# A change to a kernel

A Trainium2 kernel in raw Bass. Each change is traced through the code before it is run; then its result is given, and at the end why.

## The inputs

The reference program's inputs, by name, type and shape:

~~~text
x: float32 [6250, 256]
src: int32 [100000]
dst: int32 [100000]
L0_gnn_W_self: float32 [256, 256]
L0_gnn_W_neigh: float32 [256, 256]
L0_gnn_b: float32 [256]
L0_ffn_gamma: float32 [256]
L0_ffn_beta: float32 [256]
L0_ffn_Wr: float32 [256, 8]
L0_ffn_br: float32 [8]
L0_ffn_W1: float32 [8, 256, 512]
L0_ffn_b1: float32 [8, 512]
L0_ffn_W2: float32 [8, 512, 256]
L0_ffn_b2: float32 [8, 256]
~~~

## The kernel

This version passes the check below. Parts that the changes do not touch are left out, as marked.

~~~python
import math
from contextlib import ExitStack
import concourse.bass as bass
from concourse import mybir
P = 128
F32 = mybir.dt.float32
I32 = mybir.dt.int32
U32 = mybir.dt.uint32
ALU = mybir.AluOpType
ACT = mybir.ActivationFunctionType
AX = mybir.AxisListType
EPS = 1e-5
GT = 4
GS = 4
ROWS_AHEAD = 2
LC = 7
CHUNKS = (3, *[LC] * 6, 4)
AHEAD = 5
XF = 3
XP = 6
XR = 9
XW = 3
XY = 6
CONSTS = 16
EMPTY = 18
SHARE = 17 * P
RAW = 6
DENSE_BLOCKS = (0, 3, 6, 9, 18, 27, 47)
DENSE_GAP = (1.25, 2.3)
MERGE_CLAIMS = ((28, 12), (32, 16), (36, 20), (40, 24), (44, 28))
LAST_CLAIM = 40
MERGES_BESIDE = (3, 3, 3, 2, 2, 2, 2, 2)
TILES_BEHIND = 2
MERGE_BUFFERS = 15
MERGE_SEMS = 4
STAGE_BUFFERS = 3
FIRST_LIST = 8
LIST_STEP = 4
FINISH_GAP = (3.45, 3.18)
TILE_GAP = 1.75
BLOCK_STEPS = {"turn": (0, 0), "copy": (1, 0), "product": (2, 1), "x1": (3, 1), "root": (3, 1), "normal": (4, 2),
# ... lines 42 to 44 left out
TILE_STEPS = {"turn": (0, 0), "copy": (1, 0), "hidden": (2, 1), "bias": (3, 1), "gelu": (3, 1), "result": (4, 2),
              "weigh": (5, 2), "store": (7, 4), "add": (9, 5)}
DENSE_STEPS = {"hidden": (0, 0), "bias": (1, 0), "gelu": (1, 0), "result": (2, 1), "sum": (3, 1)}
def plan(NB, NG, NE):
    done_at = []
    for n in range(NB - 1):
        g = int((NG * GT * P * math.sqrt((NB - 1 - n) / NB) - 1024) // (GT * P))
        done_at.append(NG - 1 - max(g, 0))
    done_at.append(NG - 1)
# ... lines 54 to 113 left out
def build(nc, x, src, dst, w_self, w_neigh, b_gnn, gamma, beta, w_r, b_r, w1, b1, w2, b2, out):
    NP, D = x.shape
    NB = NP // P
    NT = src.shape[1]
    NG = NT // GT
    DK = D // P
    NE, _, H = w1.shape
    HK = H // P
    R = D + 1
    NJ_ALL = (2 * NP + NE * (P - 1)) // P
    CAP = 3 * SHARE
    FILLS = NE * SHARE // (2 * P)
    first_of = [sum(CHUNKS[:c]) for c in range(len(CHUNKS) + 1)]
    LC_N = len(CHUNKS)
    assert CAP >= NP + P and NE * SHARE % (2 * P) == 0
    assert first_of[-1] == NB and NG % GS == 0 and NJ_ALL <= P and DK == 2 and NE == 8
    done_at, block_at, dense_at, lists, tile_at, list_of, order, merges = plan(NB, NG, NE)
    NJ = len(list_of)
    EARLY = NE * len(DENSE_BLOCKS)
    UNITS = EARLY + NJ
    STAGE_MERGES = len([at for n, tiles, at in merges if at is not None])
# ... lines 135 to 146 left out
    DENSE = max(block_at["router"][NB - 1], tile_at["hidden"][-1] + 1)
    END = max(tile_at["add"][-1] + 1, DENSE + NE + 1)
    table = nc.dram_tensor("feature_table", [NP, D], F32, kind="Internal").ap()
    expert_out = nc.dram_tensor("expert_out", [NE * CAP + EMPTY * P, D], F32, kind="Internal").ap()
    rows_tab = nc.dram_tensor("expert_rows", [NE * CAP + EMPTY * P, R], F32, kind="Internal").ap()
    def load_values(engine, row, most, **check):
        return nc.values_load_multi_w_load_instructions(row, engines=[engine], min_val=0, max_val=most, **check)[1]
    unchecked = {"skip_runtime_bounds_check_because": "worked out on the chip from node numbers, within these bounds"}
    with ExitStack() as ctx:
        def sb(name, shape, dt=F32):
            return ctx.enter_context(nc.sbuf_tensor(name, shape, dt))
        def sem(name):
            return ctx.enter_context(nc.semaphore(name))
        bank = [ctx.enter_context(nc.psum_tensor(f"bank{i}", [P, 512], F32)) for i in range(8)]
# ... lines 161 to 169 left out
        agg = sb("agg", [P, NB + 1, D + 1])
        ring = sb("ring", [P, GS * GT, D + 1])
        onehot = sb("onehot", [P, GS, GT, P])
        onehot_flat = onehot[:, :, :, :].rearrange("p a b c -> p (a b c)")
        sums_again = onehot_flat[:, GT * P:GT * P + D]
        ws_sb = sb("ws_sb", [P, DK, D])
        wn_sb = sb("wn_sb", [P, DK, D])
# ... lines 177 to 196 left out
        empty_row = sb("empty_row", [P, R])
        src_sb = sb("src_sb", [P, NT], I32)
        dst_i = sb("dst_i", [P, NT], I32)
        inside = sb("inside", [P, NT])
# ... lines 201 to 243 left out
        tile_0 = sb("tile_0", [1, NE + 1])
        tile_d = sb("tile_d", [1, NE])
        reach = sb("reach", [1, NJ_ALL, NE])
        list_f = sb("list_f", [1, 2, NJ_ALL])
        list_i = sb("list_i", [1, NJ_ALL, 2], I32)
        end_i = sb("end_i", [1, NE], I32)
        spread = [sb(f"spread{c}", [P, NE]) for c in range(2)]
        two_shares = sb("two_shares", [P, 2])
        dense_t = dst_i[:, 0:DK * P].bitcast(F32).rearrange("p (k t) -> p k t", k=DK)
        assert 2 * D + DK * P <= NT
        pair = [sb(f"pair{k}", [P, 2 * D]) for k in range(STAGE_BUFFERS - 1)]
        ring_flat = ring[:, :, :].rearrange("p a b -> p (a b)")
        merge_b = [dst_i[:, DK * P:DK * P + 2 * D].bitcast(F32), *(m[:, :] for m in pair)]
        merge_b += [ring_flat[:, k * 2 * D:(k + 1) * 2 * D] for k in range(GS * GT * (D + 1) // (2 * D))]
        merge_b += [onehot_flat[:, k * 2 * D:(k + 1) * 2 * D] for k in range(MERGE_BUFFERS - len(merge_b))]
        again_b = merge_b[0]
        snap = sb("snap", [1, len(MERGE_CLAIMS) + 1, NE])
        first_pass = sb("first_pass", [1, NE])
        late = sb("late", [1, len(MERGE_CLAIMS) + 4])
        row = [sb(f"row{s}", [P, R]) for s in range(XR)]
        row_t = [sb(f"row_t{s}", [P, DK, P]) for s in range(2)]
        in_scratch = NT // D
        y_out = [inside[:, s * D:(s + 1) * D] for s in range(in_scratch)] + [sb(f"y_out{s}", [P, D]) for s in range(in_scratch, XY)]
        small_in, dst_in, src_in, w2_in = (sem(n) for n in ("small_in", "dst_in", "src_in", "w2_in"))
        x_in = [sem(f"x_in{c}") for c in range(LC_N)]
        consts, agg_zero, ring_ones = (sem(n) for n in ("consts", "agg_zero", "ring_ones"))
        var_ready, root_ready, stats_ready, feat_ready = (sem(n) for n in ("var_ready", "root_ready", "stats_ready", "feat_ready"))
        table_out = sem("table_out")
        trash_out = sem("trash_out")
        base_ready, base_bc, miss_sum, miss_bc, miss_ready = (
            sem(n) for n in ("base_ready", "base_bc", "miss_sum", "miss_bc", "miss_ready"))
        chain = sem("chain")
        gathered = [sem(f"gathered{q}") for q in range(GS)]
        hot_ready, summed, added = (sem(n) for n in ("hot_ready", "summed", "added"))
        m_idx, m_gathered, m_hot, m_sum, m_add, edges_done = (
            sem(n) for n in ("m_idx", "m_gathered", "m_hot", "m_sum", "m_add", "edges_done"))
        gate_pe, gate_act, gate_dve, gate_pool, gate_sp = (sem(f"gate_{n}") for n in ("pe", "act", "dve", "pool", "sp"))
        class Pass:
            def __init__(self, name, planned):
                self.planned = planned
                def one(n):
                    return sem(f"{name}_{n}")
                def ring_of(n, depth):
                    return [sem(f"{name}_{n}{s}") for s in range(depth if planned else 1)]
                self.sums_set = one("sums_set")
                self.sums_turned = one("sums_turned")
                self.sums_copied = one("sums_copied")
                self.produced = one("produced")
                self.x1_set = one("x1_set")
                self.moments = one("moments")
                self.root = one("root")
                self.normal = one("normal")
                self.second = one("second")
                self.normal_turned = one("normal_turned")
                self.normal_copied = one("normal_copied")
                self.routed = one("routed")
                self.lead_set = one("lead_set")
                self.shared = one("shared")
                self.chosen = one("chosen")
                self.placed = one("placed")
                self.acc_set = one("acc_set")
                self.rows_set = one("rows_set")
                self.counted = one("counted")
                self.listed = one("listed")
                self.ends_out = one("ends_out")
# ... lines 309 to 327 left out
            def nth(self, n):
                return rank[n] if self.planned else n
            def unit(self, j):
                return unit_of_tile[j] if self.planned else j
            def slot(self, n, depth):
                return n % depth if self.planned else 0
            def use(self, n, depth):
                return n // depth + 1 if self.planned else n + 1
            def freed(self, n, depth):
                return max(n - depth + 1, 0) if self.planned else n
        main, again = Pass("p", True), Pass("r", False)
        d_hidden, d_biased, d_gelu, d_result, d_sum, d_share, d_out = (
            sem(n) for n in ("d_hidden", "d_biased", "d_gelu", "d_result", "d_sum", "d_share", "d_out"))
        halved, merged = sem("halved"), sem("merged")
        taken = [sem(f"taken{k}") for k in range(MERGE_SEMS)]
        assert len(x_in) >= STAGE_BUFFERS and len(merges) - STAGE_MERGES <= MERGE_BUFFERS + STAGE_BUFFERS
        LAST = NB - 1
        block = ctx.enter_context(nc.Block())
        def group_row(t, i):
            if GS <= t < RAW:
                return rows[2 * (t - GS) + i // 2][:, i % 2, :]
            return ring[:, (t if t < GS else t - RAW + GS) % GS * GT + i, :]
        def nodes(t, b):
            return t[bass.ds(b * P, P), :]
        def blocks_in(t, step, ahead=0):
            return [n for n in range(NB) if block_at[step][n] - ahead == t]
        def routed_in(t, step):
            return [n for n in blocks_in(t, step) if n < LAST and n not in DENSE_BLOCKS]
        def tiles_in(t, step, ahead=0):
            return [j for j in range(NJ) if tile_at[step][j] - ahead == t]
        def early_in(t, step, ahead=0):
            return [u for u in range(EARLY) if dense_at[step][u] - ahead == t]
        def merges_in(t, ahead=0):
            return [i for i in range(STAGE_MERGES) if merges[i][2] - ahead == t]
        def merges_beside(e):
            return range(STAGE_MERGES + sum(MERGES_BESIDE[:e]), min(STAGE_MERGES + sum(MERGES_BESIDE[:e + 1]), len(merges)))
        def tiles_put(hold, S, count):
            if S.planned:
                for k in range(2):
                    hold(S.y_put[k], 16 * ((count + 1 - k) // 2))
            else:
                hold(S.y_put[0], 16 * count)
        def x1_of(S, n):
            return agg[:, NB - 1 - n, 0:D] if S.planned else agg[:, bass.ds(n, 1), 0:D].rearrange("p o d -> p (o d)")
        def slots_at(S, n):
            return slots_of[:, NB - 1 - n, :] if S.planned else slot_1[:, :]
        def dense_in(t):
            return [e for e in range(NE) if DENSE + e == t]
        list_at = {n: c for c, (n, upto_n) in enumerate(lists)}
        @block.sync
        def _(sp):
            def hold(s, v):
                if isinstance(v, int) and v == 0:
                    return
                sp.wait_ge(s, v)
                if not isinstance(v, int):
                    sp.sem_inc(gate_sp, 1)
            sp.dma_start(dst_i[:, :], dst).then_inc(dst_in, 16)
            x_v, table_v = (t.rearrange("(b p) d -> p b d", p=P) for t in (x, table))
            sp.dma_start(src_sb[:, :], src).then_inc(src_in, 16)
            for c in range(0, LC_N, 2):
                s = slice(first_of[c], first_of[c + 1])
# ... lines 390 to 404 left out
            def load_nodes(S, n, b):
                s = S.slot(n, XF)
                hold(S.x1_set, S.freed(n, XF))
                sp.dma_start(xf[s][:, :], nodes(x, b)).then_inc(S.node_in[s], 16)
                sp.dma_start(ff[s][:, :], nodes(table, b)).then_inc(S.node_in[s], 16)
            def store_merged(i):
                k = merge_buffer[i]
                sp.wait_ge(merged, i + 1)
                sp.dma_start(nodes(out, NB - 1 - merges[i][0]), merge_b[k][:, 0:D]).then_inc(x_in[k] if k < STAGE_BUFFERS else d_out, 16)
            def all_placed(S, n):
                if S.planned:
                    for m in range(max(rank[n] - XP + 1, 0), rank[n] + 1):
                        sp.wait_ge(S.scattered[m % XP], 32 * (m // XP + 1))
                else:
                    sp.wait_ge(S.scattered[0], 32 * (n + 1))
            def close_lists(S, n_lists):
                sp.wait_ge(S.listed, n_lists)
                for e0 in range(0, NE, 4):
                    ends = load_values(mybir.EngineType.SP, end_i[0:1, e0:e0 + 4], NE * CAP - P, **unchecked)
                    for end in ends:
                        sp.dma_start(rows_tab[bass.ds(end, P), :], empty_row[:, :]).then_inc(S.ends_out, 16)
                sp.wait_ge(S.ends_out, 16 * NE)
            def load_early_w1(u):
                w = unit_of_dense[u] % XW
                hold(main.hidden, main.freed(unit_of_dense[u], XW))
                sp.dma_start(w1_of[w], w1[u % NE, :, :].rearrange("(k p) h -> p k h", p=P)).then_inc(main.w1_in[w], 16)
            def store_dense(d):
                sp.wait_ge(d_sum, 2 * NE * (d + 1))
                sp.dma_start(nodes(out, NB - 1 - DENSE_BLOCKS[d]), x1_of(main, DENSE_BLOCKS[d])).then_inc(d_out, 16)
            def load_rows(S, j):
                s = S.slot(j, XR)
                hold(S.y_set, S.freed(j, XR))
                at, = load_values(mybir.EngineType.SP, list_i[0:1, bass.ds(j, 1), 1], NE * CAP + (EMPTY - 1) * P, **unchecked)
                sp.dma_start(row[s][:, :], rows_tab[bass.ds(at, P), :]).then_inc(S.row_in[s], 16)
            def load_w1_of(S, j):
                w = S.slot(S.unit(j), XW)
                hold(S.hidden, S.freed(S.unit(j), XW))
                e, = load_values(mybir.EngineType.SP, list_i[0:1, bass.ds(j, 1), 0], NE - 1, **unchecked)
                sp.dma_start(w1_of[w], w1[bass.ds(e, 1), :, :].rearrange("o (k p) h -> p (o k) h", p=P)).then_inc(S.w1_in[w], 16)
            def store_rows(S, j):
                if S.planned:
                    tiles_put(hold, S, max(j - 1, 0))
                else:
                    hold(S.y_put[0], 16 * j)
                hold(S.y_set, j + 1)
                if S.planned and j == 0:
                    sp.wait_ge(trash_out, 16 * (FILLS + EMPTY + 1))
                at, = load_values(mybir.EngineType.SP, list_i[0:1, bass.ds(j, 1), 1], NE * CAP + (EMPTY - 1) * P, **unchecked)
                sp.dma_start(expert_out[bass.ds(at, P), :], y_out[S.slot(j, XY)][:, :]).then_inc(S.y_put[S.slot(j, 2)], 16)
            load_nodes(main, 0, NB - 1)
            seen = -1
# ... lines 456 to 526 left out
                def merge_again(n):
                    hold(merged, n + (len(merges) + 1))
                    sp.dma_start(nodes(out, n), again_b[:, 0:D]).then_inc(edges_done, 16)
                    hold(edges_done, n * 16 + 17)
# ... lines 531 to 534 left out
        def _(pool):
            def hold(s, v):
                if isinstance(v, int) and v == 0:
                    return
                pool.wait_ge(s, v)
                if not isinstance(v, int):
                    pool.sem_inc(gate_pool, 1)
            precise = {"allow_small_or_imprecise_dtypes": True}
            pool.memset(ones[:, :], 1.0).then_inc(consts, 1)
            pool.iota(iota[:, :], [[1, P]], base=0, channel_multiplier=0, **precise).then_inc(consts, 1)
            pool.iota(iota_p[:, :], [[0, 1]], base=0, channel_multiplier=1, **precise).then_inc(consts, 1)
            pool.iota(caps[:, :], [[SHARE, NE + 1]], base=0, channel_multiplier=0, **precise).then_inc(consts, 1)
            pool.iota(rows_128[:, :], [[P, P]], base=0, channel_multiplier=0, **precise).then_inc(consts, 1)
            pool.memset(half[:, :], 0.5).then_inc(consts, 1)
            pool.memset(signs[:, 0:1], 0.5).then_inc(consts, 1)
            pool.memset(signs[:, 1:2], -0.5).then_inc(consts, 1)
            pool.memset(eps_1[:, :], EPS).then_inc(consts, 1)
            pool.memset(eps_2[:, :], EPS * EPS).then_inc(consts, 1)
            pool.memset(empty_row[:, :], 0.0).then_inc(consts, 1)
            pool.memset(placed_so_far[:, :], 0.0).then_inc(consts, 1)
            pool.memset(handed[:, :], 0.0).then_inc(consts, 1)
            pool.memset(upto[:, :], 0.0).then_inc(consts, 1)
            pool.wait_ge(consts, 1)
            pool.affine_select(out=ident[:, :], in_=ones[:, :], compare_op=ALU.is_equal, fill=0.0,
                               base=0, pattern=[[-1, P]], channel_multiplier=1).then_inc(consts, 1)
            pool.affine_select(out=upper[:, :], in_=ones[:, :], compare_op=ALU.is_gt, fill=0.0,
                               base=0, pattern=[[1, P]], channel_multiplier=-1).then_inc(consts, 1)
            pool.memset(ring[:, :, D:D + 1], 1.0).then_inc(ring_ones, 1)
            for s in range(2 * (RAW - GS)):
                pool.memset(rows[s][:, :, D:D + 1], 1.0).then_inc(ring_ones, 1)
            def clear(lo, hi):
                for b in range(lo, hi):
                    pool.memset(agg[:, b, :], 0.0).then_inc(agg_zero, 1)
            def gather(t):
                g, q = NG - 1 - t, t % GS
                if t >= RAW:
                    pool.wait_ge(summed, (t - ROWS_AHEAD if t - GS >= RAW else t - RAW) + 1)
                if t >= GS:
                    pool.wait_ge(gathered[q], 16 * GT * (t // GS))
                for i in range(GT):
                    k = g * GT + i
                    pool.indirect_dma_start(group_row(t, i)[:, 0:D], None, x if t < RAW else table,
                                            bass.IndirectOffsetOnAxis(src_sb[:, k:k + 1], 0)).then_inc(gathered[q], 16)
            def scatter_rows(S, n):
                s = S.slot(S.nth(n), XP)
                hold(S.second, S.nth(n) + 1)
                hold(S.rows_set, S.nth(n) + 1)
                for c in range(2):
                    pool.indirect_dma_start(rows_tab, bass.IndirectOffsetOnAxis(slots_at(S, n)[:, c:c + 1], 0),
                                            rows[s][:, c, :], None).then_inc(S.scattered[s], 16)
            def take_rows(i):
                n, tiles, at = merges[i]
                k = merge_buffer[i]
                if k >= STAGE_BUFFERS:
                    pool.wait_ge(summed, NG)
                else:
                    pool.wait_ge(x_in[k], 16 * (merge_use[i] + 1))
                pool.wait_ge(taken[i % MERGE_SEMS], 32 * (i // MERGE_SEMS))
                tiles_put(hold, main, tiles)
                for c in range(2):
                    pool.indirect_dma_start(merge_b[k][:, c * D:(c + 1) * D], None, expert_out[0:NE * SHARE, :],
                                            bass.IndirectOffsetOnAxis(slots_at(main, n)[:, c:c + 1], 0)).then_inc(taken[i % MERGE_SEMS], 16)
            cleared = NB + 1 - (LC_N - 2) * LC
            clear(0, cleared)
            pool.wait_ge(src_in, 16)
            pool.wait_ge(ring_ones, 1 + 2 * (RAW - GS))
            for c in range(LC_N - 2):
                if c < RAW:
                    gather(c)
                pool.wait_ge(stats_ready, c + 2)
                clear(cleared + c * LC, cleared + (c + 1) * LC)
            pool.wait_ge(table_out, 16 * LC_N)
            for t in range(END):
                if RAW <= t < NG:
                    gather(t)
                for n in routed_in(t, "scatter"):
# ... lines 611 to 617 left out
            with pool.If(n_miss > 0):
                pool.wait_ge(dst_in, 32)
                pool.memset(ring[:, 0, D:D + 1], 1.0).then_inc(ring_ones, 1)
                with pool.Fori(0, NT) as t:
                    pool.wait_ge(m_sum, NB * t + 1)
                    pool.tensor_copy(idx[:, 0:1], src_sb[:, bass.ds(t, 1)]).then_inc(m_idx, 1)
                    pool.wait_ge(m_idx, t + 1)
                    pool.sem_inc(gate_pool, 1)
                    pool.indirect_dma_start(ring[:, 0, 0:D], None, table,
                                            bass.IndirectOffsetOnAxis(idx[:, 0:1], 0)).then_inc(m_gathered, 16)
                scatter_rows(again, 0)
                with pool.Fori(1, NB) as n:
                    scatter_rows(again, n)
                pool.wait_ge(again.y_put[0], 16 * NJ_ALL)
                def take_again(n):
                    hold(edges_done, n * 16 + 1)
                    pool.tensor_copy(slot_2[:, :], slots_of[:, bass.ds(NB - 1 - n, 1), :].rearrange("p o c -> p (o c)")).then_inc(m_idx, 1)
                    hold(m_idx, n + (NT + 1))
                    for c in range(2):
                        pool.indirect_dma_start(again_b[:, c * D:(c + 1) * D], None, expert_out,
                                                bass.IndirectOffsetOnAxis(slot_2[:, c:c + 1], 0)).then_inc(m_gathered, 16)
                take_again(0)
                with pool.Fori(1, NB) as n:
                    take_again(n)
        @block.scalar
        def _(act):
            def hold(s, v):
                if isinstance(v, int) and v == 0:
                    return
                act.wait_ge(s, v)
                if not isinstance(v, int):
                    act.sem_inc(gate_act, 1)
# ... lines 650 to 654 left out
            def root_of(c):
                lo, hi = first_of[c], first_of[c + 1]
                act.wait_ge(var_ready, c + 1)
                act.activation(rstd[:, lo:hi], mv[:, lo:hi, 1], ACT.Sqrt, bias=eps_1[:, 0:1]).then_inc(root_ready, 1)
            def raw_root_of(t):
                lo, hi = t * GT, (t + 1) * GT
                act.wait_ge(var_ready, LC_N + t + 1)
                act.activation(rstd[:, lo:hi], mv[:, lo:hi, 1], ACT.Sqrt, bias=eps_1[:, 0:1]).then_inc(root_ready, 1)
            def raw_normal(t):
                act.wait_ge(stats_ready, LC_N + t + 1)
                for i in range(t * GT, (t + 1) * GT):
                    r = group_row(t, i - t * GT)[:, 0:D]
                    last = act.activation(r, r, ACT.Identity, bias=nmr[:, i:i + 1], scale=rstd[:, i:i + 1])
                last.then_inc(feat_ready, 1)
# ... lines 669 to 685 left out
            raw_normal(3)
            for t in range(4, RAW):
                raw_root_of(t)
                raw_normal(t)
            def copy_sums(S, n):
                hold(S.produced, S.freed(n, 2))
                hold(S.sums_turned, n + 1)
                act.copy(sums_t[S.slot(n, 2)][:, :, :], sums_b[:, :].rearrange("p (k t) -> p k t", k=2 * DK)).then_inc(S.sums_copied, 1)
            def root(S, n):
                s = S.slot(n, 2)
                hold(S.moments, n + 1)
                act.activation(nscale[s][:, :], nmv[s][:, 1:2], ACT.Sqrt, bias=eps_2[:, 0:1], scale=1.0 + EPS).then_inc(S.root, 1)
            def second_row(S, n):
                s = S.slot(S.nth(n), XP)
                hold(S.normal, n + 1)
                act.copy(rows[s][:, 1, 0:D], rows[s][:, 0, 0:D]).then_inc(S.second, 1)
# ... lines 702 to 715 left out
            def shares(S, n):
                s = S.slot(n, 2)
                hold(S.lead_set, n + 1)
                act.activation(share[s][:, :], lead[s][:, :], ACT.Tanh, scale=0.5).then_inc(S.shared, 1)
            def copy_row(S, j):
                s = S.slot(j, 2)
                if not S.planned or j >= 2:
                    hold(S.hidden, unit_of_tile[j - 2] + 1 if S.planned else j)
                hold(S.row_turned, j + 1)
                for k in range(DK):
                    last = act.activation(row_t[s][:, k, :], turned_b[:, k * P:(k + 1) * P], ACT.Identity,
                                          bias=gb_sb[:, 1, k:k + 1], scale=gb_sb[:, 0, k:k + 1])
                last.then_inc(S.row_copied, 1)
            def gelu(S, u):
                s = S.slot(u, 2)
                hold(S.biased, u + 1)
                act.activation(hid[s], hid[s], ACT.Gelu).then_inc(S.gelu, 1)
            def load_w1(e):
                w = (UNITS + e) % XW
                act.dma_start(w1_of[w], w1[e, :, :].rearrange("(k p) h -> p k h", p=P)).then_inc(main.w1_in[w], 16)
            def w1_behind(u):
                if u >= UNITS - XW:
                    act.wait_ge(main.hidden, u + 1)
                    load_w1(u + XW - UNITS)
            def dense_gelu(e):
                act.wait_ge(d_biased, e + 1)
                act.activation(hid[e % 2], hid[e % 2], ACT.Gelu).then_inc(d_gelu, 1)
                if e + XW < NE:
                    act.wait_ge(d_hidden, e + 1)
                    load_w1(e + XW)
# ... lines 746 to 774 left out
                def finish_again(n):
                    copy_sums(again, n)
                    root(again, n)
                    second_row(again, n)
                    copy_normal(again, n)
                    shares(again, n)
                def tile_again(j):
                    copy_row(again, j)
                    gelu(again, j)
                finish_again(0)
                with act.Fori(1, NB) as n:
                    finish_again(n)
                tile_again(0)
                with act.Fori(1, NJ_ALL) as j:
                    tile_again(j)
        @block.tensor
        def _(pe):
            def hold(s, v):
                if isinstance(v, int) and v == 0:
                    return
                pe.wait_ge(s, v)
                if not isinstance(v, int):
                    pe.sem_inc(gate_pe, 1)
            pe.sem_inc(m_sum, 1)
            pe.wait_ge(consts, CONSTS)
            pe.wait_ge(base_ready, 1)
            pe.matmul(product_b[:, 0:NG], ones[0:1, :], base_f, start=True, stop=True).then_inc(base_bc, 1)
            pe.wait_ge(ring_ones, 1 + 2 * (RAW - GS))
            def turn(to, rows_of):
                for k in range(DK):
                    last = pe.transpose(to[:, k * P:(k + 1) * P], rows_of[:, k * P:(k + 1) * P], ident[:, :])
                return last
            def group(t):
                q = t % GS
                pe.wait_ge(hot_ready, t + 1)
                if t < RAW:
                    pe.wait_ge(feat_ready, NB + t + 1)
                pe.wait_ge(gathered[q], 16 * GT * (t // GS + 1))
                if t >= 2:
                    pe.wait_ge(added, t - 1)
                for i in range(GT):
                    last = pe.matmul(bank[t % 2][:, 0:D + 1], onehot[:, q, i, :], group_row(t, i),
                                     start=(i == 0), stop=(i == GT - 1))
                last.then_inc(summed, 1)
            issued = {"sums": 0, "normal": 0, "product": 0, "router": 0, "count": 0}
            def turn_sums(S, n, b):
                s = S.slot(n, XF)
                hold(S.normal_copied, issued["normal"] if S.planned else n)
                issued["sums"] += 1
                hold(S.node_in[s], 32 * S.use(n, XF))
                hold(S.sums_copied, S.freed(n, 1))
                if S.planned:
                    pe.wait_ge(added, max(done_at[n] + 1, block_at["turn"][n] - 1))
                    turn(sums_b[:, 0:D], agg[:, b, 0:D])
                else:
                    hold(S.sums_set, n + 1)
                    turn(sums_b[:, 0:D], sums_again)
                turn(sums_b[:, D:2 * D], ff[s]).then_inc(S.sums_turned, 1)
            def product(S, n):
                t = sums_t[S.slot(n, 2)]
                hold(S.sums_copied, n + 1)
                hold(S.x1_set, S.freed(n, 1))
                hold(S.c_choose, max(5 * issued["router"] - 4, 0) if S.planned else 5 * n)
                issued["product"] += 1
                if S.planned and n == 0:
                    pe.wait_ge(small_in, 16 * 7)
                for k in range(DK):
                    pe.matmul(product_b[:, D:2 * D], t[:, k, :], wn_sb[:, k, :], start=(k == 0), stop=(k == DK - 1))
                for k in range(DK):
                    last = pe.matmul(product_b[:, 0:D], t[:, DK + k, :], ws_sb[:, k, :], start=(k == 0), stop=(k == DK - 1))
                last.then_inc(S.produced, 1)
            def turn_normal(S, n):
                hold(S.normal, n + 1)
                hold(S.sums_copied, issued["sums"] if S.planned else n + 1)
                issued["normal"] += 1
                turn(sums_b, rows[S.slot(S.nth(n), XP)][:, 0, :]).then_inc(S.normal_turned, 1)
            def router(S, n):
                hold(S.normal_copied, n + 1)
                hold(S.x1_set, issued["product"] if S.planned else n + 1)
                issued["router"] += 1
                t = dense_t if S.planned and n in DENSE_BLOCKS else normal_t[S.slot(n, 2)]
                for k in range(DK):
                    last = pe.matmul(product_b[:, 0:NE], t[:, k, :], wr_sb[:, k, :],
                                     start=(k == 0), stop=(k == DK - 1))
                last.then_inc(S.routed, 1)
            def place(S, n):
                hold(S.chosen, n + 1)
                hold(S.acc_set, S.freed(S.nth(n), 1))
                if S.planned:
                    hold(S.c_list, max(20 * issued["count"] - 19, 0))
                pe.matmul(small_b[:, D + 16:D + 16 + NE], upper[:, :], both[S.slot(n, 2)][:, :], start=True, stop=False)
                pe.matmul(small_b[:, D + 16:D + 16 + NE], ones[:, :], placed_so_far[:, :], start=False, stop=True).then_inc(S.placed, 1)
            def count(S, c, n):
                pe.wait_ge(S.acc_set, S.nth(n) + 1)
                if c:
                    pe.wait_ge(S.listed, c)
                issued["count"] += 1
                pe.matmul(small_b[0:1, D + 32:D + 32 + NE], ones[:, 0:1], placed_so_far[:, :], start=True, stop=True).then_inc(S.counted, 1)
            def turn_row(S, j):
                hold(S.row_in[S.slot(j, XR)], 16 * S.use(j, XR))
                hold(S.row_copied, S.freed(j, 1))
                turn(turned_b, row[S.slot(j, XR)]).then_inc(S.row_turned, 1)
            def hidden(S, u, turned):
                w = S.slot(u, XW)
                hold(S.w1_in[w], 16 * S.use(u, XW))
                hold(S.biased, S.freed(u, 1))
                for c in range(HK):
                    for k in range(DK):
                        last = pe.matmul(hidden_b[:, c * P:(c + 1) * P], w1_of[w][:, k, c * P:(c + 1) * P],
                                         turned[:, k, :], start=(k == 0), stop=(k == DK - 1))
                last.then_inc(S.hidden, 1)
            def hidden_of_rows(S, j):
                hold(S.row_copied, j + 1)
                hidden(S, S.unit(j), row_t[S.slot(j, 2)])
            def result_free(i):
                if i:
                    is_tile, k = order[i - 1]
                    if is_tile:
                        pe.wait_ge(main.c_y, k + 1)
                    else:
                        pe.wait_ge(d_sum, 2 * (k + 1))
            def results(S, j):
                s = S.slot(S.unit(j), 2)
                hold(S.gelu, S.unit(j) + 1)
                if S.planned:
                    result_free(S.unit(j))
                else:
                    hold(S.c_y, j)
                e, = load_values(mybir.EngineType.PE, list_i[0:1, bass.ds(j, 1), 0], NE - 1, **unchecked)
                for k in range(HK):
                    last = pe.matmul(result_b[:, 0:D], hid[s][:, k, :],
                                     w2_sb[:, k, bass.ds(e, 1), :].rearrange("p o d -> p (o d)"), start=(k == 0), stop=(k == HK - 1))
                last.then_inc(S.result, 1)
            def early_result(u):
                hold(main.gelu, unit_of_dense[u] + 1)
                result_free(unit_of_dense[u])
                for k in range(HK):
                    last = pe.matmul(result_b[:, 0:D], hid[unit_of_dense[u] % 2][:, k, :], w2_sb[:, k, u % NE, :],
                                     start=(k == 0), stop=(k == HK - 1))
                last.then_inc(main.result, 1)
# ... lines 915 to 928 left out
            def dense_result(e):
                pe.wait_ge(d_gelu, e + 1)
                if e == 0:
                    result_free(UNITS)
                if e >= 2:
                    pe.wait_ge(d_sum, 2 * (EARLY + e - 1))
                for k in range(HK):
                    last = pe.matmul(dense_result_b[e % 2][:, 0:D], hid[e % 2][:, k, :], w2_sb[:, k, e, :],
                                     start=(k == 0), stop=(k == HK - 1))
                last.then_inc(d_result, 1)
# ... lines 939 to 979 left out
            with pe.If(n_miss > 0):
                pe.wait_ge(ring_ones, 2 + 2 * (RAW - GS))
                with pe.Fori(0, NT) as t:
                    pe.wait_ge(m_gathered, 16 * (t + 1))
# ... lines 984 to 990 left out
                def finish_again(n):
                    turn_sums(again, n, n)
                    product(again, n)
                    turn_normal(again, n)
                    router(again, n)
                    place(again, n)
                def tile_again(j):
                    turn_row(again, j)
                    hidden_of_rows(again, j)
                    results(again, j)
# ... lines 1001 to 1009 left out
        def _(dve):
            def hold(s, v):
                if isinstance(v, int) and v == 0:
                    return
                dve.wait_ge(s, v)
                if not isinstance(v, int):
                    dve.sem_inc(gate_dve, 1)
            links = [0]
            def link(ins):
                links[0] += 1
                ins.then_inc(chain, 1)
                dve.wait_ge(chain, links[0])
            def linker(s, first, count):
                done = [0]
                def after(ins):
                    done[0] += 1
                    assert done[0] <= count
                    ins.then_inc(s, 1)
                    hold(s, first + done[0])
                return after
            dve.sem_inc(m_add, 1)
            dve.wait_ge(dst_in, 16)
            dve.tensor_copy(base_f, dst_i[0:1, :].rearrange("p (g t) -> p g t", t=GT)[:, :, 0]).then_inc(base_ready, 1)
            def moments_of(c):
                lo, hi = first_of[c], first_of[c + 1]
                dve.wait_ge(x_in[c], 16)
                for b in range(lo, hi):
                    last = dve.bn_stats(stats[:, b, :], xs[:, b, :])
                link(last)
                for b in range(lo, hi):
                    last = dve.bn_aggr(mv[:, b, :], stats[:, b, :])
                last.then_inc(var_ready, 1)
            def raw_moments(t):
                lo, hi = t * GT, (t + 1) * GT
                dve.wait_ge(feat_ready, hi)
                dve.wait_ge(gathered[t % GS], 16 * GT * (t // GS + 1))
                for i in range(lo, hi):
                    last = dve.bn_stats(stats[:, i, :], group_row(t, i - lo)[:, 0:D])
                link(last)
                for i in range(lo, hi):
                    last = dve.bn_aggr(mv[:, i, :], stats[:, i, :])
                last.then_inc(var_ready, 1)
            moments_of(0)
            for c in range(LC_N):
                lo, hi = first_of[c], first_of[c + 1]
                if c + 1 < LC_N:
                    moments_of(c + 1)
                else:
                    raw_moments(0)
                    raw_moments(1)
                dve.wait_ge(root_ready, c + 1)
                link(dve.reciprocal(rstd[:, lo:hi], rstd[:, lo:hi]))
                dve.scalar_tensor_tensor(out=nmr[:, lo:hi], in0=mv[:, lo:hi, 0], scalar=-1.0, in1=rstd[:, lo:hi],
                                         op0=ALU.mult, op1=ALU.mult).then_inc(stats_ready, 1)
            def raw_scales(t):
                lo, hi = t * GT, (t + 1) * GT
                dve.wait_ge(root_ready, LC_N + t + 1)
                link(dve.reciprocal(rstd[:, lo:hi], rstd[:, lo:hi]))
                dve.scalar_tensor_tensor(out=nmr[:, lo:hi], in0=mv[:, lo:hi, 0], scalar=-1.0, in1=rstd[:, lo:hi],
                                         op0=ALU.mult, op1=ALU.mult).then_inc(stats_ready, 1)
            def one_hots(t):
                g, q = NG - 1 - t, t % GS
                if t >= GS:
                    dve.wait_ge(summed, t - GS + 1)
                dve.tensor_tensor(onehot[:, q, :, :], iota[:, :].unsqueeze(1).broadcast_to([P, GT, P]),
                                  target[:, g * GT:(g + 1) * GT].unsqueeze(2).broadcast_to([P, GT, P]),
                                  ALU.is_equal).then_inc(hot_ready, 1)
            dve.wait_ge(base_bc, 1)
            dve.wait_ge(consts, CONSTS)
            link(dve.tensor_copy(base_i[:, :], product_b[:, 0:NG]))
            by_group = inside[:, :].rearrange("p (g t) -> p g t", t=GT)
            link(dve.tensor_tensor(by_group, dst_i[:, :].rearrange("p (g t) -> p g t", t=GT),
                                   base_i[:, :].unsqueeze(2).broadcast_to([P, NG, GT]), ALU.subtract))
            dve.tensor_scalar(dst_i[:, :], dst_i[:, :], P - 1, None, ALU.bitwise_and)
            link(dve.tensor_scalar(target[:, :], inside[:, :], float(P), None, ALU.is_lt))
# ... lines 1085 to 1101 left out
            def claims():
                link(dve.tensor_scalar(inside[:, :], inside[:, :], -1.0, 1.0, ALU.mult, ALU.add))
                link(dve.tensor_reduce(n_missed[:, 0:1], inside[:, :], AX.X, ALU.add))
                link(dve.tensor_reduce(fine[:, 0:1], down, AX.X, ALU.add))
                link(dve.tensor_tensor(n_missed[0:1, 0:1], n_missed[0:1, 0:1], fine[:, 0:1], ALU.add))
                for n in range(NB - 1):
                    f, g = NB - 1 - n, NG - 1 - done_at[n]
                    last = dve.tensor_copy(claim[:, f - 1:f], block_i[:, g:g + 1])
                link(last)
                link(dve.tensor_tensor(claim[:, :], claim[:, :], iota[0:1, 1:NB], ALU.is_ge))
                link(dve.tensor_reduce(fine[:, 1:2], claim[:, :], AX.X, ALU.add))
                dve.tensor_tensor(n_missed[0:1, 0:1], n_missed[0:1, 0:1], fine[:, 1:2], ALU.add).then_inc(miss_sum, 1)
            def add_sums(t, blk):
                g = NG - 1 - t
                dve.wait_ge(summed, t + 1)
                if t:
                    dve.wait_ge(added, t)
                for n, mask in ((0, in_first), (1, in_second)):
                    a = agg[:, bass.ds(blk + n, 1), :].rearrange("p o d -> p (o d)")
                    last = dve.scalar_tensor_tensor(out=a, in0=bank[t % 2][:, 0:D + 1], scalar=mask[:, g:g + 1],
                                                    in1=a, op0=ALU.mult, op1=ALU.add)
                last.then_inc(added, 1)
            def degrees(S, n, b):
# ... lines 1125 to 1128 left out
                else:
                    dve.tensor_copy(sums_again, agg[:, bass.ds(b, 1), 0:D].rearrange("p o d -> p (o d)")).then_inc(S.sums_set, 1)
                after(dve.tensor_scalar(ninv[s][:, :], agg[:, bass.ds(b, 1), D], 1.0, None, ALU.max))
                after(dve.reciprocal(ninv[s][:, :], ninv[s][:, :]))
                x0 = xf[S.slot(n, XF)][:, :]
# ... lines 1134 to 1137 left out
            def x1_sums(S, n):
                s, s2 = S.slot(n, XF), S.slot(n, 2)
                after = linker(S.c_sum, 2 * n, 2)
                hold(S.produced, n + 1)
                after(dve.scalar_tensor_tensor(out=xf[s][:, :], in0=product_b[:, D:2 * D], scalar=ninv[s2][:, 0:1], in1=xf[s][:, :],
                                               op0=ALU.mult, op1=ALU.add))
                x1 = x1_of(S, n)
                dve.tensor_tensor(x1, xf[s][:, :], product_b[:, 0:D], ALU.add).then_inc(S.x1_set, 1)
                hold(S.x1_set, n + 1)
                after(dve.bn_stats(nstats[s2][:, :], x1))
                dve.bn_aggr(nmv[s2][:, :], nstats[s2][:, :]).then_inc(S.moments, 1)
            def normal(S, n):
# ... lines 1150 to 1155 left out
                if S.planned and n == 0:
                    dve.wait_ge(summed, RAW)
                if S.planned and n - 1 in DENSE_BLOCKS:
                    hold(S.normal_turned, n)
# ... lines 1160 to 1175 left out
            def slots(S, n, b):
# ... lines 1177 to 1185 left out
                if not S.planned:
                    dve.tensor_copy(slots_of[:, bass.ds(NB - 1 - n, 1), :].rearrange("p o c -> p (o c)"), slot_f[:, :])
                hold(S.shared, n + 1)
                dve.scalar_tensor_tensor(out=rows[s][:, :, D], in0=signs[:, :], scalar=share[s2][:, 0:1], in1=half[:, :],
# ... lines 1190 to 1234 left out
            def merge_claim(k):
                link(dve.scalar_tensor_tensor(out=fresh[:, :], in0=handed[:, :], scalar=float(P), in1=snap[:, k, :],
                                              op0=ALU.mult, op1=ALU.is_lt))
                link(dve.tensor_reduce(late[:, k:k + 1], fresh[:, :], AX.X, ALU.add))
            def share_claim():
                k = len(MERGE_CLAIMS)
                link(dve.tensor_scalar(fresh[:, :], small_b[0:1, D + 32:D + 32 + NE], float(SHARE - P), None, ALU.is_gt))
                link(dve.tensor_reduce(late[:, k:k + 1], fresh[:, :], AX.X, ALU.add))
                link(dve.scalar_tensor_tensor(out=fresh[:, :], in0=first_pass[:, :], scalar=float(P), in1=snap[:, k, :],
                                              op0=ALU.mult, op1=ALU.is_lt))
                dve.tensor_scalar(late[:, k + 2:k + 3], rest_upto[:, 0:1], float(lists[-1][1] - lists[-2][1] - NE), None, ALU.is_gt)
                link(dve.tensor_reduce(late[:, k + 1:k + 2], fresh[:, :], AX.X, ALU.add))
                link(dve.tensor_reduce(late[:, k + 3:k + 4], late[:, 0:k + 3], AX.X, ALU.add))
                dve.tensor_tensor(missed_i[:, :], late[:, k + 3:k + 4], n_missed[0:1, 1:2], ALU.add).then_inc(miss_ready, 1)
            def add_rows(i):
                k = merge_buffer[i]
                m = merge_b[k]
                after = linker(halved, i, 1)
                dve.wait_ge(taken[i % MERGE_SEMS], 32 * (i // MERGE_SEMS + 1))
                after(dve.tensor_tensor(m[:, 0:D], m[:, 0:D], m[:, D:2 * D], ALU.add))
                dve.tensor_tensor(m[:, 0:D], m[:, 0:D], x1_of(main, merges[i][0]), ALU.add).then_inc(merged, 1)
            def expert(j):
                return load_values(mybir.EngineType.DVE, list_i[0:1, bass.ds(j, 1), 0], NE - 1, **unchecked)[0]
            def hidden_bias(S, u, e):
                hold(S.result, S.freed(u, 2))
                hold(S.hidden, u + 1)
                dve.tensor_tensor(hid[S.slot(u, 2)], hidden_b[:, :].rearrange("p (k t) -> p k t", k=HK),
                                  b1_sb[:, bass.ds(e, 1), :].rearrange("p o k -> p (o k)").unsqueeze(2).broadcast_to([P, HK, P]),
                                  ALU.add).then_inc(S.biased, 1)
            def weighted(S, j, e):
                y = y_out[S.slot(j, XY)]
                after = linker(S.c_y, j, 1)
                tiles_put(hold, S, S.freed(j, XY))
                hold(S.result, S.unit(j) + 1)
                after(dve.tensor_tensor(y[:, :], result_b[:, 0:D], b2_sb[:, bass.ds(e, 1), :].rearrange("p o d -> p (o d)"),
                                        ALU.add))
                dve.tensor_scalar(y[:, :], y[:, :], row[S.slot(j, XR)][:, D:D + 1], None, ALU.mult).then_inc(S.y_set, 1)
            dense_hidden_b, dense_result_b = (hidden_b, bank[0]), (result_b, bank[1])
            def dense_shares(n, first):
                s = n % 2
                dve.wait_ge(main.chosen, n + 1)
                dve.wait_ge(main.shared, n + 1)
                after = linker(d_share, first, 3)
                after(dve.scalar_tensor_tensor(out=two_shares[:, :], in0=signs[:, :], scalar=share[s][:, 0:1], in1=half[:, :],
                                               op0=ALU.mult, op1=ALU.add))
                after(dve.tensor_scalar(spread[0][:, :], choice[s][:, 0, :], two_shares[:, 0:1], None, ALU.mult))
                after(dve.scalar_tensor_tensor(out=spread[1][:, :], in0=choice[s][:, 1, :], scalar=two_shares[:, 1:2],
                                               in1=spread[0][:, :], op0=ALU.mult, op1=ALU.add))
            def early_sum(u):
                y, e = x1_of(main, DENSE_BLOCKS[u // NE]), u % NE
                if u:
                    dve.wait_ge(d_sum, 2 * u)
                dve.scalar_tensor_tensor(out=y, in0=b2_sb[:, e, :], scalar=spread[1][:, e:e + 1], in1=y,
                                         op0=ALU.mult, op1=ALU.add).then_inc(d_sum, 1)
                dve.wait_ge(d_sum, 2 * u + 1)
                dve.wait_ge(main.result, unit_of_dense[u] + 1)
                dve.scalar_tensor_tensor(out=y, in0=result_b[:, 0:D], scalar=spread[1][:, e:e + 1], in1=y,
                                         op0=ALU.mult, op1=ALU.add).then_inc(d_sum, 1)
            def dense_bias(e):
                if e == 0:
                    dve.wait_ge(main.result, UNITS)
                if e >= 2:
                    dve.wait_ge(d_result, e - 1)
                dve.wait_ge(d_hidden, e + 1)
                dve.tensor_tensor(hid[e % 2], dense_hidden_b[e % 2][:, :].rearrange("p (k t) -> p k t", k=HK),
                                  b1_sb[:, e, :].unsqueeze(2).broadcast_to([P, HK, P]), ALU.add).then_inc(d_biased, 1)
            def dense_sum(e):
                y = x1_of(main, LAST)
                dve.wait_ge(d_sum, 2 * (EARLY + e))
                dve.scalar_tensor_tensor(out=y, in0=b2_sb[:, e, :], scalar=spread[1][:, e:e + 1], in1=y,
                                         op0=ALU.mult, op1=ALU.add).then_inc(d_sum, 1)
                dve.wait_ge(d_sum, 2 * (EARLY + e) + 1)
                dve.wait_ge(d_result, e + 1)
                dve.scalar_tensor_tensor(out=y, in0=dense_result_b[e % 2][:, 0:D], scalar=spread[1][:, e:e + 1], in1=y,
                                         op0=ALU.mult, op1=ALU.add).then_inc(d_sum, 1)
            def group_sums(t):
                hold(main.sums_turned, len([n for n in range(LAST) if block_at["turn"][n] <= t]))
                beside = [u for u in range(EARLY) if DENSE_BLOCKS[u // NE] == LAST - 1 and dense_at["sum"][u] <= t]
                if beside:
                    dve.wait_ge(d_sum, 2 * (beside[-1] + 1))
                add_sums(t - 1, window_of.pop(t - 1))
            of_tile, window_of = {}, {}
            for t in range(END):
                if t == NG:
                    group_sums(t)
                if t < NG:
                    if t % GS == 0:
                        g = NG - 1 - t
                        windows = load_values(mybir.EngineType.DVE, block_i[0:1, g - GS + 1:g + 1], NB - 1, **unchecked)
                        for i in range(GS):
                            window_of[t + i] = windows[GS - 1 - i]
                    if t + 2 < RAW:
                        raw_moments(t + 2)
                    if t + 2 < NG:
                        one_hots(t + 2)
                    if t + 2 < RAW:
                        raw_scales(t + 2)
                if t == 3:
# ... lines 1333 to 1387 left out
            with dve.If(n_miss > 0):
# ... lines 1389 to 1394 left out
                with dve.Fori(0, NT) as t:
                    with dve.Fori(0, NB) as w:
                        dve.wait_ge(m_sum, NB * t + w + 1)
                        dve.tensor_scalar(onehot[:, 0, 0, :], iota[:, :], target[:, bass.ds(t, 1)], None,
                                          ALU.is_equal).then_inc(m_hot, 1)
                        dve.wait_ge(m_hot, NB * t + w + 1)
                        m = target[:, bass.ds(t, 1)]
                        dve.tensor_scalar(m, m, float(-P), None, ALU.add)
                        dve.wait_ge(m_sum, NB * t + w + 2)
                        a = agg[:, bass.ds(w, 1), :].rearrange("p o d -> p (o d)")
                        dve.tensor_tensor(a, a, bank[0][:, 0:D + 1], ALU.add).then_inc(m_add, 1)
                        dve.wait_ge(m_add, NB * t + w + 3)
# ... lines 1407 to 1410 left out
                def finish_again(n):
                    degrees(again, n, n)
                    x1_sums(again, n)
                    normal(again, n)
                    choose(again, n)
                    slots(again, n, n)
                def tile_again(j):
                    e = expert(j)
                    hidden_bias(again, j, e)
                    weighted(again, j, e)
# ... lines 1421 to 1428 left out
                def merge_again(n):
                    hold(m_gathered, n * 32 + (16 * NT + 32))
                    dve.tensor_tensor(again_b[:, 0:D], again_b[:, 0:D], again_b[:, D:2 * D], ALU.add).then_inc(halved, 1)
                    hold(halved, n + (len(merges) + 1))
                    dve.tensor_tensor(again_b[:, 0:D], again_b[:, 0:D], x1_of(again, n), ALU.add).then_inc(merged, 1)
# ... lines 1434 to 1436 left out
def kernel(x, src, dst, L0_gnn_W_self, L0_gnn_W_neigh, L0_gnn_b, L0_ffn_gamma, L0_ffn_beta, L0_ffn_Wr, L0_ffn_br,
# ... lines 1438 to 1443 left out
    n_pad = -(-n // lc) * lc
    e_pad = -(-len(src) // (P * GT * GS)) * (P * GT * GS)
    def columns(a, fill):
        whole = np.full(e_pad, fill, a.dtype)
        whole[:len(a)] = a
        return np.ascontiguousarray(whole.reshape(-1, P).T)
# ... lines 1450 to 1460 left out
    for name, a in arrays.items():
        a = np.ascontiguousarray(a)
        feeds[f"in_{name}"] = a
        args[name] = nc.dram_tensor(f"in_{name}", a.shape, mybir.dt.from_np(a.dtype), kind="ExternalInput").ap()
    out = nc.dram_tensor("out", (n_pad + P, d), F32, kind="ExternalOutput").ap()
# ... lines 1466 to 1469 left out
~~~

## The check

Each version is built for the chip and then run in the instruction-level simulator with its race detector on. The run must end, and the outputs must be finite and agree with the reference within bounds. A version can fail by a data race, a semaphore race, a deadlock, NaN or inf, wrong values, a read of memory that it has not written, or a refusal by the build. The simulator fills memory that was never written with NaN and refuses most reads of bytes that still belong to an earlier tile.

## Change 1, to the kernel above

~~~diff
--- before.py
+++ after.py
@@ -273,7 +273,8 @@
         base_ready, base_bc, miss_sum, miss_bc, miss_ready = (
             sem(n) for n in ("base_ready", "base_bc", "miss_sum", "miss_bc", "miss_ready"))
         chain = sem("chain")
-        gathered = [sem(f"gathered{q}") for q in range(GS)]
+        most_in = [sem(f"most_in{q}") for q in range(2)]
+        last_in = [sem(f"last_in{q}") for q in range(2)]
         hot_ready, summed, added = (sem(n) for n in ("hot_ready", "summed", "added"))
         m_idx, m_gathered, m_hot, m_sum, m_add, edges_done = (
             sem(n) for n in ("m_idx", "m_gathered", "m_hot", "m_sum", "m_add", "edges_done"))
@@ -566,15 +567,18 @@
                 for b in range(lo, hi):
                     pool.memset(agg[:, b, :], 0.0).then_inc(agg_zero, 1)
             def gather(t):
-                g, q = NG - 1 - t, t % GS
+                g = NG - 1 - t
                 if t >= RAW:
                     pool.wait_ge(summed, (t - ROWS_AHEAD if t - GS >= RAW else t - RAW) + 1)
-                if t >= GS:
-                    pool.wait_ge(gathered[q], 16 * GT * (t // GS))
+                if t > RAW:
+                    pool.wait_ge(most_in[(t - 1) % 2], 16 * (GT - 1) * ((t - 1) // 2 + 1))
+                if t >= 2:
+                    pool.wait_ge(most_in[t % 2], 16 * (GT - 1) * (t // 2))
+                    pool.wait_ge(last_in[t % 2], 16 * (t // 2))
                 for i in range(GT):
                     k = g * GT + i
                     pool.indirect_dma_start(group_row(t, i)[:, 0:D], None, x if t < RAW else table,
-                                            bass.IndirectOffsetOnAxis(src_sb[:, k:k + 1], 0)).then_inc(gathered[q], 16)
+                                            bass.IndirectOffsetOnAxis(src_sb[:, k:k + 1], 0)).then_inc((most_in if i < GT - 1 else last_in)[t % 2], 16)
             def scatter_rows(S, n):
                 s = S.slot(S.nth(n), XP)
                 hold(S.second, S.nth(n) + 1)
@@ -809,7 +813,8 @@
                 pe.wait_ge(hot_ready, t + 1)
                 if t < RAW:
                     pe.wait_ge(feat_ready, NB + t + 1)
-                pe.wait_ge(gathered[q], 16 * GT * (t // GS + 1))
+                pe.wait_ge(most_in[t % 2], 16 * (GT - 1) * (t // 2 + 1))
+                pe.wait_ge(last_in[t % 2], 16 * (t // 2 + 1))
                 if t >= 2:
                     pe.wait_ge(added, t - 1)
                 for i in range(GT):
@@ -1042,7 +1047,8 @@
             def raw_moments(t):
                 lo, hi = t * GT, (t + 1) * GT
                 dve.wait_ge(feat_ready, hi)
-                dve.wait_ge(gathered[t % GS], 16 * GT * (t // GS + 1))
+                dve.wait_ge(most_in[t % 2], 16 * (GT - 1) * (t // 2 + 1))
+                dve.wait_ge(last_in[t % 2], 16 * (t // 2 + 1))
                 for i in range(lo, hi):
                     last = dve.bn_stats(stats[:, i, :], group_row(t, i - lo)[:, 0:D])
                 link(last)
~~~

### Trace

1. The hunks in order.
   - Semaphores: four `gathered[q]` become `most_in[0..1]` and `last_in[0..1]`, still four in total.
   - `gather(t)` on Pool: `q` goes. The wait on group t-4 goes. New waits cover group t-2 (both semaphores) and, for `t > RAW`, the first three DMAs of group t-1. DMAs i=0,1,2 increment `most_in[t % 2]` and i=3 increments `last_in[t % 2]`.
   - `group(t)` on PE: one wait becomes two.
   - `raw_moments(t)` on DVE: one wait becomes two.
   - No buffer, bank, shape or DMA address changes.

2. Names. `gather` used `q` only for `gathered[q]`, and both uses are replaced. `group` keeps `q = t % GS`, which `onehot[:, q, i, :]` still needs. `one_hots` has its own `q`. `m_gathered` is a separate semaphore, and no printed line outside the hunks names `gathered[...]`. `(most_in if i < GT - 1 else last_in)[t % 2]` picks a list and then an element. With GT = 4, i = 0, 1, 2 go to `most_in` and i = 3 to `last_in`.

3. Increment totals by hand. Each group adds 3*16 = 48 to `most_in` and 16 to `last_in`.
   - t=0: PE waits for 48*(0+1) = 48 and 16. Group 0 alone supplies them on parity 0.
   - t=1: 48 and 16 on parity 1.
   - t=2: Pool first waits for 48*1 and 16*1 on parity 0, which is group 0's total. PE later waits for 96 and 32.
   - t=5: Pool waits for 48*2 = 96 and 32 on parity 1, from groups 1 and 3. PE waits for 144 and 48, from groups 1, 3 and 5.
   - t=7: Pool waits for `most_in[0] >= 48*(6//2+1) = 192`, from groups 0, 2, 4 and 6. It also waits for `most_in[1] >= 144` and `last_in[1] >= 48`, from groups 1, 3 and 5. All of these were issued earlier.
   - t=101: `most_in[0] >= 48*51` covers even groups 0 to 100, which is 51 groups. `most_in[1] >= 48*50` covers odd groups 1 to 99, which is 50 groups.
   - Last, t=NG-1, odd because NG is a multiple of 4: PE waits for 48*(NG/2), which is all NG/2 odd groups.
   
   Every target equals a total that is reached.

4. Can increments of different groups satisfy one wait? The DMA page of the Trainium skill warns that two DMAs in flight on one semaphore can fill an intermediate count, and that only the full count means the data landed. Three DMAs of one group now share `most_in`, so a threshold inside a group would be unsafe. All thresholds are multiples of 48, and 48 needs all three DMAs in full. Two groups of one parity are never in flight together, because `gather(t)` waits for both `most_in[t % 2]` and `last_in[t % 2]` at group t-2's totals before its first increment. For group 6, `most_in[0]` starts at exactly 144 and reaches 192 only when all three of its DMAs have landed. `last_in[0]` goes from 48 to 64 by one DMA. The pair of waits closes this.

5. Is the partial wait for group t-1 ever used as if it proved the whole group? It covers i = 0..2 only. Pool does nothing with group t-1's rows afterwards: it issues group t, whose parity and destination both differ. PE waits for `last_in` of its own group before any matmul, and so does `raw_moments`. The fourth row block is therefore never read on the partial count.

6. Can a later group's increments overlap a consumer's wait? `gather(8)` is gated by `summed >= 3`, so it may raise `most_in[0]` above 192 while PE has not yet made its wait for group 6. Pool had to see 192 and 64 first, so group 6 had landed by then and the `>=` wait still means what it should. From t = 10 the gate is `summed >= t-1`, so groups 0..t-2 have been consumed. The same argument holds for `raw_moments(0)`, which may run after `gather(2)` or `gather(4)` has started: both were ordered after group 0's totals. No clear of these semaphores appears in the printed lines.

7. Slot reuse. `group_row` gives t=0..3 ring groups 0..3, t=4,5 `rows`, and t>=6 ring group (t-2)%4.
   - t=6 writes ring 0 after group 0 and waits for `summed >= 1`, which is group 0 consumed.
   - t=9 writes ring 3 after group 3 and waits for `summed >= 4`.
   - t=10 writes ring 0 after group 6 and waits for `summed >= 9`, more than the 7 needed.
   - t=101 writes ring 3, last held by group 97, and waits for `summed >= 100`, more than 98.
   
   These gates are unedited. PE's matmul of the earlier group follows its full gather waits, so write after write is ordered too. ACT's in-place `raw_normal` is covered by `feat_ready >= NB + t + 1` before PE reads.

8. Does removing the t-4 wait lose an ordering? `gather(t)` now requires t-2 complete, and Pool had already required t-4 complete before issuing t-2. Starting from t=4, group 0 was waited for at `gather(2)`. The old guarantee is contained in the new one. `rows` for groups 4 and 5 is later overwritten behind `summed, RAW` in `normal`, and `summed` for those groups follows both new PE waits.

9. Can the stronger waits deadlock? Each new Pool wait depends only on DMAs Pool has already issued, at values reached without PE, DVE or ACT. In the early loop, `gather(2)` waits for group 0 and `gather(3)` for group 1, reading `x` through loaded indices, so they finish by themselves. Pool then goes on to `stats_ready` and `clear` as before. In the main loop `gather(7)` needs groups 5 and 6, both issued. `gather(t)` still asks for `summed >= t-1`, which needs groups up to t-2 only, all issued and complete on their own. No cycle arises. Pool merely stalls somewhat longer before scatters and `take_rows`.

10. DVE and ACT around the raw groups. `raw_moments(t)` waits for both new semaphores before `bn_stats` reads four blocks. ACT's `raw_normal(t)` waits for `stats_ready >= LC_N + t + 1`, set by DVE after that, so its writes stay behind the gather. For t = 2..5 the DVE loop calls `raw_moments(t + 2)` with targets such as t+2 = 4: 144 and 48, supplied by groups 0, 2 and 4. All six raw gathers are issued before Pool enters its main loop.

11. Values and legality. Waits and increments use constant integers, with a DMA increment of 16. The largest count is 24*NG = 6*NT, below the 16*NT + 32 and upward that `m_gathered` waits already use. The operands of `indirect_dma_start` are unchanged, and no memory is allocated.

12. Forecast. No fault was found. The riskiest new access is PE's read of a gathered ring group while two groups of one parity share semaphores. It is closed by Pool's `most_in[t % 2]` and `last_in[t % 2]` waits at t-2's totals, together with PE's two full-count waits. The version is expected to pass. What remains is the risk of a use of `gathered` in an unprinted line.

Verdict before the run: it passes the check (chance of passing: 93 in 100).

### Result

The version passed the check. It also gave the right result on a Trainium2 chip.

## Why change 1 passed

A near version failed with a semaphore race:

~~~text
SemaphoreRace: Pool (I-3646) waits for semaphore $129 gathered2 >= 112, which can be met by Pool (I-3632) (incremented it to 80), Pool (I-3635) (incremented it to 96), Pool (I-3638) (incremented it to 112) and also by Pool (I-3635) (incremented it to 96), Pool (I-3638) (incremented it to 112), Pool (I-3641) (incremented it to 128): on hardware the wait may pass after either.
~~~

From that version to this one (the hunks that bear on the fault; 2 others are left out):

~~~diff
--- before.py
+++ after.py
@@ -274,5 +274,6 @@
             sem(n) for n in ("base_ready", "base_bc", "miss_sum", "miss_bc", "miss_ready"))
         chain = sem("chain")
-        gathered = [sem(f"gathered{q}") for q in range(GS)]
+        most_in = [sem(f"most_in{q}") for q in range(2)]
+        last_in = [sem(f"last_in{q}") for q in range(2)]
         hot_ready, summed, added = (sem(n) for n in ("hot_ready", "summed", "added"))
         m_idx, m_gathered, m_hot, m_sum, m_add, edges_done = (
@@ -567,16 +568,16 @@
                     pool.memset(agg[:, b, :], 0.0).then_inc(agg_zero, 1)
             def gather(t):
-                g, q = NG - 1 - t, t % GS
+                g = NG - 1 - t
                 if t >= RAW:
                     pool.wait_ge(summed, (t - ROWS_AHEAD if t - GS >= RAW else t - RAW) + 1)
-                if t >= GS:
-                    pool.wait_ge(gathered[q], 16 * GT * (t // GS))
                 if t > RAW:
-                    before = t - 1
-                    pool.wait_ge(gathered[before % GS], 16 * GT * (before // GS) + 16 * (GT - 1))
+                    pool.wait_ge(most_in[(t - 1) % 2], 16 * (GT - 1) * ((t - 1) // 2 + 1))
+                if t >= 2:
+                    pool.wait_ge(most_in[t % 2], 16 * (GT - 1) * (t // 2))
+                    pool.wait_ge(last_in[t % 2], 16 * (t // 2))
                 for i in range(GT):
                     k = g * GT + i
                     pool.indirect_dma_start(group_row(t, i)[:, 0:D], None, x if t < RAW else table,
-                                            bass.IndirectOffsetOnAxis(src_sb[:, k:k + 1], 0)).then_inc(gathered[q], 16)
+                                            bass.IndirectOffsetOnAxis(src_sb[:, k:k + 1], 0)).then_inc((most_in if i < GT - 1 else last_in)[t % 2], 16)
             def scatter_rows(S, n):
                 s = S.slot(S.nth(n), XP)
~~~

The easiest place to break was the new Pool wait for only the first three DMAs of group t-1. It holds because `(most_in if i < GT - 1 else last_in)[t % 2]` sends the fourth DMA to another semaphore. For t = 7, `most_in[0] >= 192` is 48 from each of groups 0, 2, 4 and 6, so all three of group 6's DMAs are needed. Group 8 cannot add to it early, because Pool issues `gather(8)` only after this wait and after `last_in[0] >= 64`.

The near version used one semaphore for all four DMAs and waited for `16 * GT * (before // GS) + 16 * (GT - 1)`. With `before` = 6 that is 64 + 48 = 112 on `gathered2`, the message's value. Group 6's four DMAs carry the count to 80, 96, 112 and 128, so any three of them, the fourth included, can meet 112. The message names two such sets, one with I-3632 and one with I-3641.

The rule is in the message, and the Trainium skill's DMA page gives the ground: DMAs in flight on one semaphore fill each other's counts, and only the full count means landed. In the near version PE still waited for the full 128 before reading, so the ambiguous wait only paced Pool. Whether it would harm a chip is not run.

The trace in hindsight. The forecast was right. Steps 4 and 5 decided it: every `most_in` threshold is a multiple of 48 that needs all three DMAs, same-parity groups never overlap in flight, and the partial wait licenses no read. Step 3's totals recount correctly, including 192, 144 and 48 at t = 7.

Step 10 has a false range: "For t = 2..5 the DVE loop calls `raw_moments(t + 2)`". The guard `if t + 2 < RAW` with RAW = 6 gives t = 0..3, hence groups 2..5. Its targets 144 and 48 for group 4 are right and the conclusion stands. Step 9 gives `summed >= t-1` for `gather(t)` without a range; as step 6 says, that holds only from t = 10. For t = 6..9 the gate is the weaker `summed >= t-5`, so step 9's conclusion also stands.

The result settles step 12's doubt about a use of `gathered` in an unprinted line, and the deadlock question of step 9.

To carry over. When a wait is meant to cover only some of a group's DMAs, check that its count is made up of exactly those DMAs and earlier ones, and that every other increment of its semaphore is ordered after the wait or after the increments that the wait counts.
